# A change to a kernel

A Trainium2 kernel in raw Bass. Each change is traced through the code before it is run; then its result is given, and at the end why.

## The inputs

From the reference program:

~~~python
kernel_name = 'mk_prb_d1_jaxref_r8_855086'
_drawn_inputs = setup_inputs
def setup_inputs(seed: int=0):
    np.random.seed(seed)
    _w = jnp.asarray
    def _L0_attn_setup():
        import jax, jax.numpy as jnp
        import numpy as np
        DIM = 128
        NUM_HEADS = 16
        key = jax.random.key(seed)
        k_x, k_qw, k_qb, k_pw, k_pb = jax.random.split(key, 5)
        x = jax.random.normal(k_x, (2, 256, DIM), dtype=jnp.float32)
        s = 1.0 / np.sqrt(DIM)
        qkv_w = jax.random.uniform(k_qw, (3 * DIM, DIM), minval=-s, maxval=s, dtype=jnp.float32)
        qkv_b = jax.random.uniform(k_qb, (3 * DIM,), minval=-s, maxval=s, dtype=jnp.float32)
        proj_w = jax.random.uniform(k_pw, (DIM, DIM), minval=-s, maxval=s, dtype=jnp.float32)
        proj_b = jax.random.uniform(k_pb, (DIM,), minval=-s, maxval=s, dtype=jnp.float32)
        return {'x': x, 'qkv_w': qkv_w, 'qkv_b': qkv_b, 'proj_w': proj_w, 'proj_b': proj_b}
    _L0_attn_in = _L0_attn_setup()
    def _L0_ffn_setup():
        import jax, jax.numpy as jnp
        import numpy as np
        B, T, D, H, E, TOPK = (2, 256, 128, 512, 8, 2)
        def sq_relu(x):
            return jnp.square(jax.nn.relu(x))
        key = jax.random.key(seed)
        ks = jax.random.split(key, 6)
        s = 0.02
        return {'x': jax.random.normal(ks[0], (B, T, D), dtype=jnp.float32), 'W_router': jax.random.normal(ks[1], (D, E), dtype=jnp.float32) * s, 'W_up': jax.random.normal(ks[2], (E, D, H), dtype=jnp.float32) * s, 'W_down': jax.random.normal(ks[3], (E, H, D), dtype=jnp.float32) * s, 'W_sh_up': jax.random.normal(ks[4], (D, H), dtype=jnp.float32) * s, 'W_sh_down': jax.random.normal(ks[5], (H, D), dtype=jnp.float32) * s}
    _L0_ffn_in = _L0_ffn_setup()
    _d = {'L0_attn_x': _L0_attn_in['x'], 'L0_attn_qkv_w': _L0_attn_in['qkv_w'], 'L0_attn_qkv_b': _L0_attn_in['qkv_b'], 'L0_attn_proj_w': _L0_attn_in['proj_w'], 'L0_attn_proj_b': _L0_attn_in['proj_b'], 'L0_ffn_W_router': _L0_ffn_in['W_router'], 'L0_ffn_W_up': _L0_ffn_in['W_up'], 'L0_ffn_W_down': _L0_ffn_in['W_down'], 'L0_ffn_W_sh_up': _L0_ffn_in['W_sh_up'], 'L0_ffn_W_sh_down': _L0_ffn_in['W_sh_down']}
    _x0 = _d['L0_attn_x']
    _d['L0_attn_x'] = jax.random.normal(jax.random.fold_in(jax.random.key(seed), 1), (16, 256, 128), dtype=_x0.dtype)
    del _x0
    return _d
def setup_inputs(seed=0):
    import zlib
    import numpy as np
    out = dict(_drawn_inputs(seed))
    spreads = {}
    factors = {'L0_ffn_W_router': 3.229, 'L0_ffn_W_up': 3.105, 'L0_ffn_W_down': 2.84}
    for name, (base, spread) in spreads.items():
        noise = np.random.default_rng([zlib.crc32(name.encode()), seed]).standard_normal(out[name].shape)
        drawn = base * np.exp(spread * noise) if base else spread * noise
        out[name] = jnp.asarray(drawn.astype(out[name].dtype))
    for name, factor in factors.items():
        out[name] = (out[name] * factor).astype(out[name].dtype)
    return out
~~~

## The kernel

This version passes the check below. Parts that the changes do not touch are left out, as marked.

~~~python
from contextlib import ExitStack
import concourse.bass as bass
from concourse import mybir
F32 = mybir.dt.float32
F32R = mybir.dt.float32r
I32 = mybir.dt.int32
ALU = mybir.AluOpType
ACT = mybir.ActivationFunctionType
AX_X = mybir.AxisListType.X
P = 128
B, T, D = 16, 256, 128
NH, HD = 16, 8
QUADS, LANES = 4, 4
TT = T // P
TILES = B * TT
E, H = 8, 512
# ... lines 17 to 21 left out
VW = 32
ONE = 2 * HD
CHUNK = 4
CHUNKS = TILES // CHUNK
# ... lines 26 to 32 left out
ROUTED_AT = 8
TURN = {(-2, 3): 1, (-2, 5): 2, (-1, 0): 3, (-1, 2): 4, (-1, 4): 5, (-1, 6): 6, (-1, 7): 7}
ROUTE = {(-2, 2): 0, (-1, 1): 1, (-1, 3): 2, (-1, 4): 3, (-1, 5): 4, (-1, 7): 5, (0, 0): 6, (0, 1): 7}
# ... lines 36 to 41 left out
WIDE = 256
FILL = {(-2, 3): 22, (-1, 0): 16}
def build(nc, x, wqkvT, bqkv, wprojT, bproj, w_router, w_up, w_down, w_sup, w_sdown, slots, results, out):
    with ExitStack() as ctx:
        def sb(name, shape, dt=F32):
            return ctx.enter_context(nc.sbuf_tensor(name, shape, dt))
        def bank(name, n=1):
            return ctx.enter_context(nc.psum_tensor(name, [P, 512 * n], F32))
        def sem(name):
            return ctx.enter_context(nc.semaphore(name))
        X = sb("X", [P, TILES, D])
        xT_hi = sb("xT_hi", [P, B * T], F32R)
        xT_lo = sb("xT_lo", [P, B * T], F32R)
        up_hi = sb("up_hi", [P, H], F32R)
        up_lo = sb("up_lo", [P, H], F32R)
        block_w = sb("block_w", [P, 4, H])
        block_hi = sb("block_hi", [P, 2, H], F32R)
        block_lo = sb("block_lo", [P, 2, H], F32R)
        block_relu = sb("block_relu", [P, 2, 2 * T])
        down_w = sb("down_w", [P, FFNS, HC, D])
        w_hi = sb("w_hi", [P, E + 3 * D], F32R)
        w_lo = sb("w_lo", [P, E + 3 * D], F32R)
        wv_hi, wv_lo = (w[:, E:E + D] for w in (w_hi, w_lo))
# ... lines 65 to 67 left out
        ident = sb("ident", [P, P])
        bias = sb("bias", [P, 2])
        bias_rows = sb("bias_rows", [P, 2 * D])
# ... lines 71 to 84 left out
        gathered = sb("gathered", [P, 2, 2 * TT, D])
        resid = sb("resid", [P, 2, TT * D])
        early = sb("early", [P, EARLY, TT * D])
        later = sb("later", [P, 2, TILES * E])
        same = sb("same", [P, E])
        part_hi = sb("part_hi", [P, 2, 2, T], F32R)
        part_lo = sb("part_lo", [P, 2, 2, T], F32R)
        q_bands = sb("q_bands", [P, BANDS, QUADS, T], F32R)
        k_bands = sb("k_bands", [P, BANDS, QUADS, T], F32R)
        v_ones = sb("v_ones", [P, 2, TT, NH * VW])
        probs = sb("probs", [P, 4, 1024])
        maxes = sb("maxes", [P, 2, TT, LANES, 2])
        max_rows = sb("max_rows", [8, 2, T], F32R)
        out_raw = sb("out_raw", [P, 2, T])
        recips = sb("recips", [P, 2, 2 * TT * LANES])
        attn = sb("attn", [P, TT, D])
# ... lines 101 to 106 stand in the diff
        wst = gathered[:, 1].rearrange("p a d -> p (a d)")[:, 0:3 * D]
        xs = [a.rearrange("p (k d) -> p k d", d=D)[:, 2 * k:2 * k + 2]
# ... lines 109 to 114 stand in the diff
            w = TILES * E
            return down_w[:, LATE:].rearrange("p e c d -> p (e c d)")[:, k * w:k * w + w].rearrange("p (t e) -> p t e", e=E)
        sbank = bank("sbank", 2)
        tbank = bank("tbank", 2)
        obank = bank("obank")
        pbank = bank("pbank")
        wbank = bank("wbank")
        fbank = bank("fbank")
# ... lines 123 to 135 left out
        v_ones_set = sem("v_ones_set")
# ... lines 137 to 140 left out
        bias_in_bank = sem("bias_in_bank")
        bias_ready = sem("bias_ready")
# ... lines 143 to 147 left out
        wqk_split = sem("wqk_split")
        pooled_ready = sem("pooled_ready")
        chunk_turned = sem("chunk_turned")
# ... lines 151 to 156 stand in the diff
        same_ready = sem("same_ready")
        later_ready = sem("later_ready")
        tile_sums_done = sem("tile_sums_done")
# ... lines 160 to 179 left out
        resid_loaded = [sem("resid_loaded0"), sem("resid_loaded1")]
        resid_biased = sem("resid_biased")
        qk_projected = sem("qk_projected")
# ... lines 183 to 189 stand in the diff
        relu_ready = sem("relu_ready")
        hidden0_ready = sem("hidden0_ready")
        hidden1_ready = sem("hidden1_ready")
# ... lines 193 to 198 left out
        values_done = sem("values_done")
# ... lines 200 to 208 left out
        def wait(eng, s, n):
            if n > 0:
                eng.wait_ge(s, n)
# ... lines 212 to 233 left out
        def _(sp):
            xv = x.rearrange("b (t p) d -> p (b t) d", p=P)
            ov = out.rearrange("b (t p) d -> p (b t) d", p=P)
            def tokens(k, t0, t1):
                sp.dma_start(X[:, t0:t1, :], xv[:, t0:t1, :]).then_inc(tokens_loaded[k], 16)
            tokens(0, 0, 4)
            for k, (dst, src) in enumerate(((wst[:], wqkvT), (rows[0:1, 0:384], bqkv), (rows[0:1, 384:512], bproj),
                                            (wrouter[:], w_router))):
                sp.dma_start(dst, src).then_inc(weights_loaded[k], 16)
            tokens(1, 4, 12)
            tokens(2, 12, 20)
            sp.dma_start(rawsh, w_sup).then_inc(shared_up_loaded, 16)
            tokens(3, 20, 26)
            tokens(4, 26, 32)
            sp.dma_start(down_w[:, 0], w_sdown.rearrange("(c p) d -> p c d", p=P)).then_inc(shared_down_loaded, 16)
            rows_of = wprojT.rearrange("(n g q d) c -> n q g d c", n=2, g=2, q=LANES)
            for n in range(2):
                for q in range(LANES):
                    for g in range(2):
                        to = 64 * n + 16 * q + HD * g
                        sp.dma_start(wproj[to:to + HD], rows_of[n, q, g]).then_inc(weights_loaded[4], 16)
            sp.wait_ge(bands_set, 2)
            def residual(b):
                sp.dma_start(resid[:, b % 2, :].rearrange("p (t d) -> p t d", t=TT),
                             xv[:, b * TT:b * TT + TT, :]).then_inc(resid_loaded[b % 2], 16)
            def place(c, dst, src, part):
                sp.dma_start(dst[part::4, c % BANDS, :, :].bitcast(F32), src.bitcast(F32)).then_inc(bands_placed[c % 2], 16)
            def bands(c):
                r = c % 2
                sp.wait_ge(qk_hi_ready, c + 1)
                if c == 1:
                    sp.wait_ge(slots_zeroed, 32)
                wait(sp, scores_T_done, (c - BANDS + 1) * SLOTS)
# ... lines 267 to 270 left out
                sp.wait_ge(qk_lo_ready, c + 1)
                place(c, q_bands, part_lo[:, r, 0, :], 1)
                place(c, k_bands, part_lo[:, r, 1, :], 2)
            def maxima(c, n):
                sp.wait_ge(max_rows_ready, 2 * c + n + 1)
                sp.dma_start(q_bands[TOP::32, c % BANDS, 2 * n:2 * n + 2, :].bitcast(F32),
                             max_rows[:, n, :].bitcast(F32)).then_inc(maxes_placed[n], 16)
            def store(c):
                sp.wait_ge(batch_final, c + 1)
                sp.dma_start(ov[:, c * TT:c * TT + TT, :], X[:, c * TT:c * TT + TT, :]).then_inc(stored, 16)
            def body(b):
# ... lines 282 to 285 left out
                if has_maxima(b):
                    maxima(b + 1, 0)
                    wait(sp, batch_added, b)
# ... lines 289 to 298 left out
            def routed():
                sp.wait_ge(scattered[0], 16 * TILES)
                sp.wait_ge(scattered[1], 16 * TILES)
                def load(q, slot):
                    rows_ = slots[bass.ds(q * 2 * P, 2 * P), :].rearrange("(k p) d -> p k d", p=P)
                    sp.dma_start(xs[slot], rows_).then_inc(pair_loaded[slot], 16)
                def load_next(q, slot):
                    sp.wait_ge(pair_turned, q + 1)
                    load(q + 4, slot)
                    sp.wait_ge(block_lo_ready, q + 1)
                    load_w(q + 4, slot)
                def store_result(q, r):
                    sp.wait_ge(result_ready, q + 1)
                    rows_ = results[bass.ds(q * 2 * P, 2 * P), :].rearrange("(k p) d -> p k d", p=P)
                    sp.dma_start(rows_, ys[:, 2 * r:2 * r + 2, :]).then_inc(result_stored[r], 16)
                for q in range(4):
                    if q == 2:
                        sp.wait_ge(batch_projected, ROUTED_AT)
# ... lines 317 to 320 left out
                with sp.Fori(0, rounds) as i:
# ... lines 322 to 329 left out
            for b in ITERATIONS:
                body(b)
                if b in (1, 2, 4, 5):
                    if b == 4:
                        sp.wait_ge(block_expert_ready, 3)
# ... lines 335 to 340 stand in the diff
                    routed()
            for c in range(len(FINAL), B):
                store(c)
            sp.wait_ge(stored, 16 * B)
        @block.gpsimd
        def _(pool):
            nc.gpsimd.memset(ident[:], 0.0).then_inc(ident_ready, 1)
            pool.wait_ge(ident_ready, 1)
            nc.gpsimd.affine_select(out=ident[:], in_=ident[:], compare_op=ALU.not_equal, fill=1.0, base=0,
                                    pattern=[[-1, P]], channel_multiplier=1).then_inc(ident_ready, 1)
            nc.gpsimd.memset(k_bands[:].bitcast(F32), 1.0).then_inc(bands_set, 1)
            nc.gpsimd.memset(v_ones[:], 0.0).then_inc(v_ones_set, 1)
            pool.wait_ge(v_ones_set, 1)
            nc.gpsimd.memset(v_ones[:].rearrange("p r t (h c) -> p (r t h) c", c=VW)[:, :, ONE:ONE + 1], 1.0).then_inc(v_ones_set, 1)
            def selectors():
                nc.gpsimd.memset(sel, 1.0).then_inc(selectors_ready, 1)
                pool.wait_ge(selectors_ready, 1)
                nc.gpsimd.affine_select(out=sel[:, 0, :], in_=sel[:, 0, :], compare_op=ALU.is_gt, fill=0.0, base=0,
# ... lines 359 to 363 left out
            def add_bias(b):
                pool.wait_ge(resid_loaded[b % 2], 16 * (b // 2 + 1))
                x2 = resid[:, b % 2, :].rearrange("p (t d) -> p t d", t=TT)
                nc.gpsimd.tensor_tensor(x2, x2, bias_rows[:, D:].unsqueeze(1).to_broadcast([P, TT, D]),
                                        ALU.add).then_inc(resid_biased, 1)
# ... lines 369 to 392 left out
            for h in range(2):
                nc.gpsimd.tensor_copy(later[:, h, 0:TILES * E].rearrange("p (t e) -> p t e", e=E),
                                      same[:].unsqueeze(1).to_broadcast([P, TILES, E])).then_inc(later_ready, 1)
                pool.wait_ge(later_ready, 2 * h + 1)
                nc.gpsimd.affine_select(out=later[:, h, 0:TILES * E], in_=later[:, h, 0:TILES * E], compare_op=ALU.is_gt, fill=0.0,
                                        base=-P * h, pattern=[[1, TILES * E]], channel_multiplier=-1).then_inc(later_ready, 1)
# ... lines 399 to 401 left out
            for c in range(CHUNKS - POOLED, CHUNKS):
                for t in range(CHUNK * c, CHUNK * c + CHUNK):
# ... lines 404 to 410 stand in the diff
                    add_bias(b)
                if b == FIRST[0]:
                    pool.wait_ge(places_ready, 2)
                    pool.wait_ge(slots_zeroed, 32)
                if b == ROUTED_AT + 1:
# ... lines 416 to 421 stand in the diff
                        if FIRST <= (b, j) < (ROUTED_AT + 1, 0) and sent < 2 * TILES:
                            if k == 0:
# ... lines 424 to 426 left out
                    if b > ROUTED_AT:
# ... lines 428 to 430 left out
            for n in range(fetched, 4 * B):
                collect(n)
        @block.scalar
        def _(act):
            def high_part(c):
                act.wait_ge(chunk_turned, c + 1)
                nc.scalar.activation(xT_hi[:, 512 * c:512 * c + 512], t_half[c % 2], ACT.Copy).then_inc(xT_hi_ready, 1)
# ... lines 438 to 440 left out
            def standardise(c):
                for t in range(CHUNK * c, CHUNK * c + CHUNK):
                    ins = nc.scalar.activation(X[:, t, :], X[:, t, :], ACT.Identity, bias=norms[:, 2, t:t + 1],
                                               scale=norms[:, 1, t:t + 1])
                ins.then_inc(scaled_ready, 1)
            def prepare(c):
# ... lines 447 to 451 left out
                if c == 3:
                    roots(3, 3 * CHUNK, TILES)
# ... lines 454 to 457 left out
            roots(1, 0, CHUNK)
            high_part(0)
            act.wait_ge(bias_ready, 1)
            def after(b):
                if b == -2:
                    act.wait_ge(bands_set, 2)
                    some, all_ = 2 * QUADS * T, NT * D
                    src = q_bands[:, 1:3].rearrange("p c g t -> p (c g t)").bitcast(F32)
                    dst = slots.rearrange("(p t) d -> p (t d)", p=P)
                    act.dma_start(dst[:, 0:4 * some].rearrange("p (n w) -> p n w", w=some),
                                  src.unsqueeze(1).to_broadcast([P, 4, some])).then_inc(slots_zeroed, 16)
# ... lines 469 to 483 stand in the diff
                for qk in range(2):
                    ins = nc.scalar.activation(part_hi[:, c % 2, qk, :], pbank[:, qk * T:qk * T + T], ACT.Identity,
                                               bias=bias[:, qk:qk + 1])
                ins.then_inc(qk_hi_ready, 1)
            def keep_output(c, n):
                act.wait_ge(values_done, c * QUADS + 2 * n + 2)
                wait(act, out_turned, 2 * (c - 1) + n + 1)
                nc.scalar.activation(out_raw[:, n], obank[:, n * T:n * T + T], ACT.Copy).then_inc(out_kept, 1)
            def keep_maxima(c, n):
                act.wait_ge(maxes_turned, 2 * c + n + 1)
                wait(act, maxes_placed[n], 16 * c)
                a = T * (1 - n)
                nc.scalar.activation(max_rows[:, n, :], wbank[0:8, a:a + T], ACT.Copy).then_inc(max_rows_ready, 1)
            def keep_attn_T(c, with_maxima):
# ... lines 498 to 500 left out
                wait(act, batch_projected, c)
                nc.scalar.activation(attn_T[:], wbank[:, 0:T], ACT.Copy).then_inc(attn_T_ready, 1)
            def relu(c, n):
                act.wait_ge(up_done, 2 * c + n + 1)
                if n == 0:
                    wait(act, hidden1_ready, c)
                else:
                    act.wait_ge(hidden0_ready, c + 1)
                nc.scalar.activation(relu_T[:], fbank[:], ACT.Relu).then_inc(relu_ready, 1)
            def square(c):
                act.wait_ge(relu_ready, 2 * c + 1)
                wait(act, batch_projected, c)
                nc.scalar.activation(hidden_T[:, 0:2, :].rearrange("p c m -> p (c m)"), relu_T[:], ACT.Square).then_inc(hidden0_ready, 1)
            def body(b):
                F, A, N, Q = has_end(b), has_values(b), has_maxima(b), has_projections(b)
                for j in range(SLOTS):
                    if A:
                        act.wait_ge(scores_T_done, b * SLOTS + j + 1)
                        wait(act, values_done, b * QUADS + j // 2 - 1)
                        nc.scalar.activation(probs[:, j % 4, :], tbank[:], ACT.Exp, scale=SCALE).then_inc(exps_ready, 1)
# ... lines 521 to 533 left out
                    if j == 4 and F:
                        keep_attn_T(b - 1, N)
                    if j == 4 and N:
# ... lines 537 to 542 stand in the diff
                    act.wait_ge(s, n)
            def step(p, i, c):
                if has(p + 1):
                    act.wait_ge(block_w_loaded[(c + 1) % 4], i * 16 + ((c + 1) // 4 + 1) * 16)
                    wait_any(block_up_done, p * 2)
                    nc.scalar.activation(block_hi[:, (c + 1) % 2, :], block_w[:, (c + 1) % 4, :], ACT.Copy).then_inc(block_hi_ready, 1)
                if has(p):
                    for k in range(2):
                        act.wait_ge(block_up_done, p * 2 + (k + 1))
                        wait_any(block_squared, p * 2 + (k - 1))
                        nc.scalar.activation(block_relu[:, k, :], (t_half, (wbank[:], fbank[:]))[c % 2][k], ACT.Relu).then_inc(block_relu_ready, 1)
                if has(p + 1):
                    act.wait_ge(pair_turned, p + 2)
                    nc.scalar.activation(pair_hi[:].rearrange("p k d -> p (k d)"), s_half[0][:, 0:2 * P],
                                         ACT.Copy).then_inc(pair_hi_ready, 1)
                if has(p - 1):
# ... lines 559 to 561 left out
                    nc.scalar.activation(ys[:, 2 * r:2 * r + 2, :].rearrange("p k d -> p (k d)"), pbank[:, 0:2 * D],
                                         ACT.Copy).then_inc(result_ready, 1)
            for b in ITERATIONS:
# ... lines 565 to 570 stand in the diff
            chain = [0]
            def link(ins):
                chain[0] += 1
                ins.then_inc(dve_link, 1)
                dve.wait_ge(dve_link, chain[0])
            def statistics(t0, t1):
# ... lines 577 to 584 left out
                nc.vector.tensor_scalar(norms[:, 0, t0:t1], mean_var[:, t0:t1, 1], EPS, None, ALU.add).then_inc(variances_ready, 1)
# ... lines 586 to 601 left out
            def low_part(c):
                dve.wait_ge(xT_hi_ready, c + 1)
                cols = slice(512 * c, 512 * c + 512)
# ... lines 605 to 639 left out
            nc.vector.tensor_copy(bias_rows[:], wbank[:, 128:384]).then_inc(bias_ready, 1)
# ... lines 641 to 644 left out
            nc.vector.tensor_tensor(w_lo[:, 0:E], wrouter[:], w_hi[:, 0:E].bitcast(F32), ALU.subtract).then_inc(wrouter_split, 1)
            dve.wait_ge(ident_ready, 2)
            nc.vector.tensor_reduce(same[:], ident[:].rearrange("p (k e) -> p e k", e=E), AX_X, ALU.add).then_inc(same_ready, 1)
            dve.wait_ge(tokens_loaded[1], 16)
            statistics(CHUNK, 3 * CHUNK)
            Xf = X[:].rearrange("p t d -> p (t d)")
            def bc(ap):
                return ap.unsqueeze(2).to_broadcast([P, TILES, E])
            ends = tile_counts[:, 3, :]
            def choose(j):
                p, work, rest = table(0), table(3), table(4)
                wt = rank[:].unsqueeze(1).to_broadcast([P, TILES, E])
# ... lines 657 to 660 left out
                def first(k):
                    link(nc.vector.tensor_reduce(chosen_rows[:, 2, :], work, AX_X, ALU.max))
                    link(nc.vector.tensor_tensor(table(1 + k), work, bc(chosen_rows[:, 2, :]), ALU.is_equal))
# ... lines 664 to 670 stand in the diff
                if j == 2:
                    best(0, p)
                if j == 3:
                    first(0)
                if j == 4:
                    link(nc.vector.tensor_scalar(rest, table(1), -2.0, None, ALU.mult))
                    link(nc.vector.tensor_tensor(rest, rest, p, ALU.add))
                if j == 5:
                    best(1, rest)
                if j == 6:
                    first(1)
                    nc.vector.tensor_tensor(table(5), table(1), table(2), ALU.add).then_inc(chosen_ready, 1)
                if j == 7:
                    link(nc.vector.tensor_tensor(chosen_rows[:, 2, :], chosen_rows[:, 0, :], chosen_rows[:, 1, :], ALU.add))
                    link(nc.vector.tensor_scalar(chosen_rows[:, 2, :], chosen_rows[:, 2, :], 1e-6, None, ALU.add))
# ... lines 686 to 688 left out
            def place(j):
# ... lines 690 to 711 left out
                if j == 4:
# ... lines 713 to 717 left out
                    nc.vector.tensor_scalar(block_down[:], block_expert[:], 1.0, float(H), ALU.add, ALU.mult).then_inc(block_expert_ready, 1)
                    nc.vector.tensor_scalar(block_up[:], block_expert[:], float(P), None, ALU.mult).then_inc(block_expert_ready, 1)
            def low_qk(c):
                dve.wait_ge(qk_hi_ready, c + 1)
                for qk in range(2):
                    ins = nc.vector.scalar_tensor_tensor(
                        out=part_lo[:, c % 2, qk, :], in0=pbank[:, qk * T:qk * T + T], scalar=bias[:, qk:qk + 1],
                        in1=part_hi[:, c % 2, qk, :].bitcast(F32), op0=ALU.add, op1=ALU.subtract)
                ins.then_inc(qk_lo_ready, 1)
            def row_maxima(c, j):
                g, pair = j // 2, j % 2
                dve.wait_ge(scores_done, c * SLOTS + j + 1)
                wait(dve, maxes_turned, 2 * (c - 1) + g // 2 + 1)
                nc.vector.tensor_reduce(maxes[:, g // 2, :, 2 * pair:2 * pair + 2, g % 2].rearrange("p t q -> p q t"),
                                        sbank[:].rearrange("p (q t k) -> p q t k", q=2, t=TT), AX_X, ALU.max,
                                        negate=True).then_inc(maxes_ready, 1)
            def hidden1(c):
                dve.wait_ge(relu_ready, 2 * c + 2)
# ... lines 736 to 748 stand in the diff
                m = wbank[:, 0:TT * P].rearrange("p (t q c) -> p t q c", t=TT, q=LANES)
                nc.vector.reciprocal(recips[:, n, :].rearrange("p (t q g) -> p t q g", t=TT, q=LANES), m[:, :, :, ONE::HD]).then_inc(recips_ready, 1)
                dve.wait_ge(recips_ready, 2 * c + n + 1)
                for t in range(TT):
                    ins = nc.vector.tensor_tensor(
                        attn[:, t, 64 * n:64 * n + 64].rearrange("p (q g d) -> p q g d", q=LANES, g=2),
                        m[:, t, :, 0:ONE].rearrange("p q (g d) -> p q g d", g=2),
                        recips[:, n, :].rearrange("p (t q g) -> p t q g", t=TT, q=LANES)[:, t].unsqueeze(3).to_broadcast([P, LANES, 2, HD]),
                        ALU.mult)
                ins.then_inc(attn_ready, 1)
            def add_batch(c):
# ... lines 760 to 763 left out
                nc.vector.tensor_tensor(early[:, c, :] if c < EARLY else Xf[:, c * TT * D:(c + 1) * TT * D], fbank[:, 0:T], resid[:, c % 2, :],
                                        ALU.add).then_inc(batch_added, 1)
            def first_expert(c):
                dve.wait_ge(batch_added, c + 1)
                dve.wait_ge(rows_gathered[c % 2], (c // 2 + 1) * 64)
                for t in range(TT):
                    o = X[:, c * TT + t, :]
                    nc.vector.scalar_tensor_tensor(out=o, in0=gathered[:, c % 2, t, :], scalar=chosen_rows[:, 0, c * TT + t:c * TT + t + 1],
                                                   in1=early[:, c, t * D:t * D + D] if c < EARLY else o, op0=ALU.mult, op1=ALU.add).then_inc(first_expert_added, 1)
            def second_expert(c):
                dve.wait_ge(first_expert_added, (c + 1) * TT)
# ... lines 775 to 779 left out
            def body(b):
                F, A, N, Q = has_end(b), has_values(b), has_maxima(b), has_projections(b)
                for j in range(SLOTS):
                    if (b, j) in TURN:
                        prepare(TURN[b, j])
                    for k in CHOOSE.get((b, j), ()):
# ... lines 786 to 788 left out
                    if N:
# ... lines 790 to 794 left out
                    if j == 2 and Q:
                        low_qk(b + 2)
                    if j == 3 and F:
# ... lines 798 to 805 stand in the diff
                        add_batch(b - 1)
            def wait_any(s, n):
                if not isinstance(n, int) or n > 0:
                    dve.wait_ge(s, n)
            def step(p, i, c):
                if has(p + 1):
                    dve.wait_ge(block_hi_ready, p + 2)
                    nc.vector.tensor_tensor(block_lo[:, (c + 1) % 2, :], block_w[:, (c + 1) % 4, :],
                                            block_hi[:, (c + 1) % 2, :].bitcast(F32), ALU.subtract).then_inc(block_lo_ready, 1)
                if has(p):
                    for k in range(2):
# ... lines 817 to 819 left out
                        nc.vector.tensor_tensor(hr[:, c % 2, 2 * k:2 * k + 2, :].rearrange("p c m -> p (c m)"), block_relu[:, k, :],
                                                block_relu[:, k, :], ALU.mult).then_inc(block_squared, 1)
# ... lines 822 to 836 left out
        def _(pe):
            def three(o, lh, ll, rh, rl):
                nc.tensor.matmul(o, lh, rl, start=True, stop=False)
                nc.tensor.matmul(o, ll, rh, start=False, stop=False)
                return nc.tensor.matmul(o, lh, rh, start=False, stop=True)
            def transposed(c):
                if c == 0:
                    pe.wait_ge(tokens_ready, 1)
                elif c < CHUNKS - POOLED:
                    pe.wait_ge(scaled_ready, c)
                else:
                    pe.wait_ge(pooled_ready, c + 1 - (CHUNKS - POOLED))
                wait(pe, xT_lo_ready, c - 1)
                for t in range(CHUNK):
                    ins = nc.tensor.transpose(t_half[c % 2][:, t * P:t * P + P], X[:, CHUNK * c + t, :], ident[:])
                ins.then_inc(chunk_turned, 1)
# ... lines 853 to 865 stand in the diff
            for qk in range(2):
                a = 1024 + D * qk
                nc.tensor.matmul(wbank[:, qk:qk + 1], rows[0:1, a:a + D], rows[0:1, 512:513], start=True, stop=True)
            nc.tensor.matmul(wbank[:, 128:384], rows[0:1, 512:640], rows[0:1, 256:512],
                             start=True, stop=True).then_inc(bias_in_bank, 1)
            fill(6)
            transposed(0)
            fill(7)
            pe.wait_ge(wqk_split, 1)
            chosen = table(5).rearrange("p t e -> p (t e)")
            def sum_tiles():
                pe.wait_ge(chosen_ready, 1)
                pe.wait_ge(selectors_ready, 4)
                for h in range(2):
                    ins = nc.tensor.matmul(fbank[:, h * P:h * P + P], chosen[:, h * P:h * P + P], sel[:, 1, :], start=True, stop=True)
                ins.then_inc(tile_sums_done, 1)
            def count():
                pe.wait_ge(tile_sums_kept, 1)
                pe.wait_ge(later_ready, 4)
                n = TILES * E
                nc.tensor.matmul(fbank[:, 0:n], sel[:, 0, :], chosen, start=True, stop=False)
                for h in range(2):
                    nc.tensor.matmul(fbank[:, 0:n], tile_sums[:, h, :], later[:, h, 0:n], start=False, stop=h == 1)
                for h in range(2):
                    ins = nc.tensor.matmul(fbank[:, n:n + E], tile_sums[:, h, :], same[:], start=h == 0, stop=h == 1)
                ins.then_inc(counted, 1)
            def tokens_T(c):
                cols = slice(c * T, c * T + T)
# ... lines 894 to 913 stand in the diff
                    if c == 0:
                        pe.wait_ge(counts_kept, 1)
                else:
                    pe.wait_ge(relu_ready, 2 * c + 1)
                for k in range(2):
                    w = slice((2 * n + k) * P, (2 * n + k + 1) * P)
                    ins = three(fbank[:, k * T:k * T + T], up_hi[:, w], up_lo[:, w], *tokens_T(c))
                ins.then_inc(up_done, 1)
            def down_and_project(c, t):
                pe.wait_ge(hidden0_ready, c + 1)
                pe.wait_ge(hidden1_ready, c + 1)
                o, s = fbank[:, t * D:t * D + D], slice(t * P, t * P + P)
# ... lines 926 to 929 left out
                if t == TT - 1:
                    ins.then_inc(batch_projected, 1)
            def turn(c, n):
                pe.wait_ge(out_kept, 2 * c + n + 1)
                for t in range(TT):
                    ins = nc.tensor.transpose(wbank[:, t * P:t * P + P], out_raw[:, n, t * P:t * P + P], ident[:])
                ins.then_inc(out_turned, 1)
            def turn_maxima(c, n):
                pe.wait_ge(maxes_ready, c * SLOTS + 4 * n + 4)
                for t in range(TT):
                    a = T * (1 - n) + t * P
                    ins = nc.tensor.transpose(wbank[0:8, a:a + P], maxes[:, n, t].rearrange("p q g -> p (q g)"), ident[:])
                ins.then_inc(maxes_turned, 1)
            def turn_attn(c):
                pe.wait_ge(attn_ready, 2 * c + 2)
                for t in range(TT):
                    ins = nc.tensor.transpose(wbank[:, t * P:t * P + P], attn[:, t, :], ident[:])
                ins.then_inc(attn_turned, 1)
            def values(c, g):
# ... lines 949 to 954 stand in the diff
                for kt in range(TT):
                    for q in range(LANES):
                        e = probs[:, (2 * g + 1 - q // 2) % 4, (2 * (q % 2) + kt) * T:(2 * (q % 2) + kt + 1) * T]
                        at, n = (4 * g + q) * VW - HD * (g % 2), g // 2
                        ins = nc.tensor.matmul(obank[32 * q:32 * q + 32, n * T:n * T + T], v_ones[:, c % 2, kt, at:at + VW], e,
                                               start=kt == 0 and g % 2 == 0, stop=kt == 1 and g % 2 == 1)
                ins.then_inc(values_done, 1)
            def scores(b, j):
                N, A = has_maxima(b), has_values(b)
                g, pair = j // 2, j % 2
                r, r1 = b % BANDS, (b + 1) % BANDS
                if N:
                    if j == 0:
                        pe.wait_ge(bands_placed[(b + 1) % 2], 96 * ((b + 1) // 2 + 1))
                    wait(pe, maxes_ready, (b + 1) * SLOTS + j)
                if A:
# ... lines 971 to 974 left out
                    wait(pe, exps_ready, b * SLOTS + j)
# ... lines 976 to 991 left out
            def body(b):
                F, A, N, Q = has_end(b), has_values(b), has_maxima(b), has_projections(b)
                for j in range(SLOTS):
                    if b == -1 and j == 0:
                        pe.wait_ge(v_ones_set, 2)
                        pe.wait_ge(weights_loaded[4], 16 * NH)
# ... lines 998 to 1001 left out
                    if j == 0:
                        if A:
                            wait(pe, attn_ready, 2 * b - 1)
# ... lines 1005 to 1024 left out
                            turn(b - 1, 1)
                        if A:
                            values(b, 0)
# ... lines 1028 to 1035 stand in the diff
                        if N:
                            if b == 0:
                                pe.wait_ge(max_rows_ready, 2)
# ... lines 1039 to 1043 left out
                    if j == 6 and A:
                        if F:
                            pe.wait_ge(attn_T_ready, b)
                        if N:
                            pe.wait_ge(max_rows_ready, 2 * b + 3)
                        turn(b, 0)
# ... lines 1050 to 1056 stand in the diff
                        route(ROUTE[b, j])
            def wait_any(s, n):
                if not isinstance(n, int) or n > 0:
# ... lines 1060 to 1062 left out
            def step(p, i, c):
                if has(p):
# ... lines 1065 to 1068 left out
                    for m in range(HC):
                        o = (t_half, (wbank[:], fbank[:]))[c % 2][m // 2][:, m % 2 * T:m % 2 * T + T]
                        w = slice(m * P, m * P + P)
                        ins = three(o, block_hi[:, c % 2, w], block_lo[:, c % 2, w], xh, xl)
                        if m % 2:
                            ins.then_inc(block_up_done, 1)
                if has(p + 1):
                    pe.wait_ge(pair_loaded[(c + 1) % 4], i * 16 + ((c + 1) // 4 + 1) * 16)
                    for k in range(2):
                        ins = nc.tensor.transpose(s_half[0][:, k * P:k * P + P], xs[(c + 1) % 4][:, k, :], ident[:])
                    ins.then_inc(pair_turned, 1)
                if has(p - 1):
# ... lines 1081 to 1083 left out
                    for k in range(2):
                        for m in range(HC):
                            ins = nc.tensor.matmul(pbank[:, k * D:k * D + D], hr[:, (c - 1) % 2, m, k * P:k * P + P],
                                                   Dnf[:, bass.ds(at + m * D, D)], start=m == 0, stop=m == HC - 1)
                    ins.then_inc(pair_down_done, 1)
                if has(p + 1):
                    pe.reg_load(experts[(c - 1) % 2], block_down[0:1, bass.ds(p + 1, 1)])
            def routed():
# ... lines 1092 to 1098 stand in the diff
                pe.wait_ge(block_expert_ready, 2)
                pe.wait_ge(down_loaded, 16 * E)
                steps(step, pe)
                pe.wait_ge(result_ready, PAIRS)
            for b in ITERATIONS:
                body(b)
                if b == -1:
                    pe.wait_ge(xT_lo_ready, CHUNKS)
                if b == ROUTED_AT:
# ... lines 1108 to 1127 left out
~~~

## The check

Each version is built for the chip and then run in the instruction-level simulator with its race detector on. The run must end, and the outputs must be finite and agree with the reference within bounds. A version can fail by a data race, a semaphore race, a deadlock, NaN or inf, wrong values, a read of memory that it has not written, or a refusal by the build. The simulator fills memory that was never written with NaN and refuses most reads of bytes that still belong to an earlier tile.

## Change 1, to the kernel above

~~~diff
--- before.py
+++ after.py
@@ -101,6 +101,7 @@
         attn_T = sb("attn_T", [P, T])
         relu_T = sb("relu_T", [P, 2 * T])
         hidden_T = sb("hidden_T", [P, HC, T])
+        v_late = sb("v_late", [P, B - 10, TT * (E + D)])
         rows = probs[0:1].rearrange("p a b -> p (a b)")
         sel = gathered[:, 0, 0:2, :]
         rawsh = out_raw[:].rearrange("p n t -> p (n t)")
@@ -109,6 +110,15 @@
               for a in (gathered[:, 1].rearrange("p a d -> p (a d)"), relu_T[:]) for k in range(2)]
         hr = probs[:, 0:2].rearrange("p r (c m) -> p r c m", c=HC)
         ys = gathered[:, 0]
+        def v_home(c):
+            w = TT * (E + D)
+            if c < 7:
+                a = block_w[:].rearrange("p r h -> p (r h)")[:, c * w:c * w + w]
+            elif c < 10:
+                a = block_relu[:].rearrange("p r h -> p (r h)")[:, (c - 7) * w:(c - 6) * w]
+            else:
+                a = v_late[:, c - 10, :]
+            return a.rearrange("p (t w) -> p t w", t=TT)
         tile_sums = gathered[:, 0, 2:4, :]
         counts = down_w[:, LATE:].rearrange("p e c d -> p (e c d)")[:, 6 * TILES * E:7 * TILES * E + E]
         def table(k):
@@ -151,6 +161,7 @@
         xT_hi_ready = sem("xT_hi_ready")
         xT_lo_ready = sem("xT_lo_ready")
         logits_ready = sem("logits_ready")
+        v_kept = sem("v_kept")
         exp_logits_ready = sem("exp_logits_ready")
         dve_link = sem("dve_link")
         selectors_ready = sem("selectors_ready")
@@ -183,7 +194,6 @@
         qk_hi_ready = sem("qk_hi_ready")
         qk_lo_ready = sem("qk_lo_ready")
         bands_placed = [sem("bands_placed0"), sem("bands_placed1")]
-        v_projected = sem("v_projected")
         v_ready = sem("v_ready")
         attn_turned = sem("attn_turned")
         attn_T_ready = sem("attn_T_ready")
@@ -335,6 +345,7 @@
                     for e in {1: range(2), 2: range(2, 4), 4: range(4, 6), 5: range(6, 8)}[b]:
                         sp.dma_start(down_w[:, e + 1], w_down[e].rearrange("(c p) d -> p c d", p=P)).then_inc(down_loaded, 16)
                 if b == 6:
+                    sp.wait_ge(v_ready, 7)
                     for q in range(4):
                         load_w(q, q)
                 if b == ROUTED_AT:
@@ -404,7 +415,17 @@
                     ins = nc.gpsimd.tensor_scalar(X[:, t, :], X[:, t, :], mean_var[:, t, 0:1], norms[:, 1, t:t + 1],
                                                   ALU.subtract, ALU.mult)
                 ins.then_inc(pooled_ready, 1)
+            def keep_values(c):
+                pool.wait_ge(v_kept, c + 1)
+                wait(pool, values_done, (c - 1) * QUADS)
+                nc.gpsimd.tensor_tensor(
+                    v_ones[:, c % 2, :, :].rearrange("p t (h c) -> p t h c", c=VW)[:, :, :, 0:HD],
+                    v_home(c)[:, :, E:].rearrange("p t (h d) -> p t h d", d=HD),
+                    bias_rows[:, 0:D].rearrange("p (h d) -> p h d", d=HD).unsqueeze(1).to_broadcast([P, TT, NH, HD]),
+                    ALU.add).then_inc(v_ready, 1)
             pool.wait_ge(bias_ready, 1)
+            pool.wait_ge(v_ones_set, 2)
+            keep_values(0)
             sent, fetched = 0, 0
             for b in range(B):
                 if b < 2:
@@ -416,6 +437,8 @@
                     for r in range(2):
                         pool.wait_ge(result_stored[r], 16 * ((PAIRS + 1 - r) // 2))
                 for j in range(SLOTS):
+                    if j == 2 and b + 1 < B:
+                        keep_values(b + 1)
                     if b > 1 and j == 3:
                         add_bias(b)
                     for k in range(SHARE[j]):
@@ -469,15 +492,22 @@
                     act.dma_start(dst[:, 4 * some:], src[:, 0:all_ - 4 * some]).then_inc(slots_zeroed, 16)
             def routing(b, j):
                 if (b, j) == (0, 2):
-                    act.wait_ge(logits_ready, CHUNKS)
-                    nc.scalar.activation(table(0).rearrange("p t e -> p (t e)"), fbank[:, 0:TILES * E], ACT.Exp,
-                                         scale=-1.0).then_inc(exp_logits_ready, 1)
+                    act.wait_ge(v_kept, B)
+                    for c0, c1, a in ((0, 7, block_w), (7, 10, block_relu), (10, B, v_late)):
+                        n = (c1 - c0) * TT
+                        a = a[:].rearrange("p r h -> p (r h)")[:, 0:n * (E + D)].rearrange("p (t w) -> p t w", t=n)
+                        nc.scalar.activation(table(0)[:, c0 * TT:c1 * TT, :], a[:, :, 0:E], ACT.Exp, scale=-1.0).then_inc(exp_logits_ready, 1)
                 if (b, j) == (1, 0):
                     act.wait_ge(tile_sums_done, 1)
                     nc.scalar.activation(tile_sums.rearrange("p h d -> p (h d)"), fbank[:, 0:2 * P], ACT.Copy).then_inc(tile_sums_kept, 1)
                 if (b, j) == (1, 1):
                     act.wait_ge(counted, 1)
                     nc.scalar.activation(counts, fbank[:, 0:TILES * E + E], ACT.Copy).then_inc(counts_kept, 1)
+            def keep_route(c):
+                for h, b in enumerate((fbank, obank)):
+                    act.wait_ge(logits_ready, 2 * c + h + 1)
+                    nc.scalar.activation(v_home(2 * c + h), b[:].rearrange("p (t w) -> p t w", t=TT)[:, :, 0:E + D],
+                                         ACT.Copy).then_inc(v_kept, 1)
             def high_qk(c):
                 act.wait_ge(qk_projected, c + 1)
                 wait(act, bands_placed[c % 2], 96 * (c // 2))
@@ -537,6 +567,8 @@
                         keep_maxima(b + 1, 0)
                     if (b, j) in TURN:
                         prepare(TURN[b, j])
+                    if (b, j) in ROUTE:
+                        keep_route(ROUTE[b, j])
                     routing(b, j)
             def wait_any(s, n):
                 if not isinstance(n, int) or n > 0:
@@ -565,6 +597,7 @@
                 body(b)
                 after(b)
                 if b == ROUTED_AT:
+                    act.wait_ge(v_ready, 10)
                     steps(step, act)
         @block.vector
         def _(dve):
@@ -664,7 +697,7 @@
                 if j == 0:
                     for e in range(E):
                         nc.vector.memset(rank[:, e:e + 1], float(E - e))
-                    dve.wait_ge(exp_logits_ready, 1)
+                    dve.wait_ge(exp_logits_ready, 3)
                     link(nc.vector.tensor_scalar(p, p, 1.0, None, ALU.add))
                 if j == 1:
                     link(nc.vector.reciprocal(p, p))
@@ -736,13 +769,6 @@
                 wait(dve, batch_projected, c)
                 nc.vector.tensor_tensor(hidden_T[:, 2:4, :].rearrange("p c m -> p (c m)"), relu_T[:], relu_T[:],
                                         ALU.mult).then_inc(hidden1_ready, 1)
-            def keep_values(c):
-                dve.wait_ge(v_projected, c + 1)
-                nc.vector.tensor_tensor(
-                    v_ones[:, c % 2, :, :].rearrange("p t (h c) -> p t h c", c=VW)[:, :, :, 0:HD],
-                    pbank[:, 0:2 * D].rearrange("p (t h d) -> p t h d", t=TT, d=HD),
-                    bias_rows[:, 0:D].rearrange("p (h d) -> p h d", d=HD).unsqueeze(1).to_broadcast([P, TT, NH, HD]),
-                    ALU.add).then_inc(v_ready, 1)
             def normalise(c, n):
                 dve.wait_ge(out_turned, 2 * c + n + 1)
                 wait(dve, attn_turned, c)
@@ -798,8 +824,6 @@
                         normalise(b - 1, 1)
                     if j == 4 and F:
                         hidden1(b - 1)
-                    if j == 5 and N:
-                        keep_values(b + 1)
                     if j == 6 and A:
                         normalise(b, 0)
                     if j == 7 and F:
@@ -853,13 +877,16 @@
             def route(c):
                 pe.wait_ge(wrouter_split, 1)
                 pe.wait_ge(xT_lo_ready, c + 1)
-                for t in range(CHUNK * c, CHUNK * c + CHUNK):
-                    cols = slice(t * P, t * P + P)
-                    ins = three(fbank[:, t * E:t * E + WIDE], xT_hi[:, cols], xT_lo[:, cols], w_hi[:, 0:WIDE], w_lo[:, 0:WIDE])
-                ins.then_inc(logits_ready, 1)
-            def fill(n):
+                for h, b in enumerate((fbank, obank)):
+                    wait(pe, v_kept, 2 * c + h - 1)
+                    for t in range(TT):
+                        a = (2 * c + h) * T + t * P
+                        cols = slice(a, a + P)
+                        ins = three(b[:, t * WIDE:t * WIDE + WIDE], xT_hi[:, cols], xT_lo[:, cols], w_hi[:, 0:WIDE], w_lo[:, 0:WIDE])
+                    ins.then_inc(logits_ready, 1)
+            def fill(n, to=obank):
                 for _ in range(n):
-                    nc.tensor.matmul(obank[:, 0:P], ident[:], ident[:], start=True, stop=True)
+                    nc.tensor.matmul(to[:, 0:P], ident[:], ident[:], start=True, stop=True)
             pe.wait_ge(ident_ready, 2)
             fill(11)
             pe.wait_ge(bias_spread, 1)
@@ -894,20 +921,10 @@
                 return xT_hi[:, cols], xT_lo[:, cols]
             def project(c):
                 pe.wait_ge(xT_lo_ready, c // 2 + 1)
-                wait(pe, v_ready, c - 1)
+                wait(pe, qk_lo_ready, c)
                 for qk in range(2):
                     ins = three(pbank[:, qk * T:qk * T + T], wqk_hi[:, qk, :], wqk_lo[:, qk, :], *tokens_T(c))
                 ins.then_inc(qk_projected, 1)
-            def project_values(c):
-                if c + 1 < B:
-                    pe.wait_ge(qk_lo_ready, c + 2)
-                else:
-                    pe.wait_ge(v_ready, c)
-                h, l = tokens_T(c)
-                for t in range(TT):
-                    s = slice(t * P, t * P + P)
-                    ins = three(pbank[:, t * D:t * D + D], h[:, s], l[:, s], wv_hi, wv_lo)
-                ins.then_inc(v_projected, 1)
             def up(c, n):
                 if n == 0:
                     wait(pe, batch_added, c)
@@ -949,6 +966,8 @@
                 pe.wait_ge(exps_ready, c * SLOTS + 2 * g + 2)
                 if g == 0:
                     pe.wait_ge(v_ready, c + 1)
+                    if c == 0:
+                        pe.wait_ge(v_kept, B)
                     wait(pe, out_kept, 2 * c)
                 if g == 2:
                     pe.wait_ge(out_kept, 2 * c + 1)
@@ -1028,8 +1047,6 @@
                     if j == 3:
                         if F:
                             up(b - 1, 1)
-                        if N:
-                            project_values(b + 1)
                     if j == 4:
                         if F:
                             turn_attn(b - 1)
@@ -1050,7 +1067,9 @@
                         values(b, 2)
                     if j == 7 and F:
                         down_and_project(b - 1, 1)
-                    fill(FILL.get((b, j), 0))
+                    if (b, j) in FILL:
+                        pe.wait_ge(bias_ready, 1)
+                        fill(FILL[b, j], wbank)
                     if (b, j) in TURN:
                         transposed(TURN[b, j])
                     if (b, j) in ROUTE:
@@ -1092,7 +1111,6 @@
                 pe.wait_ge(maxes_ready, (ROUTED_AT + 2) * SLOTS)
                 pe.wait_ge(exps_ready, (ROUTED_AT + 1) * SLOTS)
                 pe.wait_ge(qk_lo_ready, ROUTED_AT + 3)
-                pe.wait_ge(v_ready, ROUTED_AT + 2)
                 pe.wait_ge(attn_ready, 2 * ROUTED_AT + 1)
                 pe.wait_ge(max_rows_ready, 2 * ROUTED_AT + 3)
                 pe.wait_ge(batch_added, ROUTED_AT)
~~~

### Trace

1. Hunks in order.
   - SBUF adds `v_late` [P, 6, 272].
   - `v_home(c)` lays 272 floats per batch into `block_w` (c<7), `block_relu` (7–9) or `v_late` (10–15).
   - Semaphore `v_kept` is added and `v_projected` removed.
   - SP waits `v_ready` 7 before the first `load_w`.
   - `keep_values` moves from Vector to GpSimd, at j==2 with one early call.
   - ACT `routing` at (0,2) becomes three Exp pieces, and `keep_route` is new. ACT waits `v_ready` 10 before `steps`.
   - Vector waits `exp_logits_ready` 3 and loses its `keep_values`.
   - PE `route` uses `fbank` and `obank`. Loop `fill` moves to `wbank`. `project` waits `qk_lo_ready`. `project_values` goes. `values(0,0)` waits `v_kept` 16. `routed` loses a `v_ready` wait.

2. Shapes. w = 2·(8+128) = 272.
   - `block_w` has 4·512 = 2048 floats, and seven batches need 1904. `block_relu` has 1024, and three need 816. `v_late` has exactly six.
   - The Exp views give n = 14, 6 and 12 tiles, and 14·136 = 1904, 6·136 = 816, 12·136 = 1632. `table(0)` rows 0–13, 14–19 and 20–31 cover all 32 tiles.
   - The token order of `v_home(c)[t]` is tile 2c+t, and `route` takes columns (2c+h)·256 + t·128. These agree.

3. Matmul content. Each `three` writes 256 columns at 0 or 256 of one 2 KiB bank. Columns 0–7 are logits, and 8–135 are the product with `wv`, since `wv_hi` is `w[:, E:E + D]`.
   - Is `wv` split by then? The earlier `route` already read `w_hi[:, 0:WIDE]` and `w_lo[:, 0:WIDE]` under the same waits, so that read is not new.
   - The t=1 `start` clears the bits of the whole bank, but the t=0 group has ended, and the Trainium skill's PSUM page says only bits are cleared, not data. No partial sum is lost.

4. `fbank`/`obank` handshake. `route(0)` waits nothing on either bank; `logits_ready` goes to 1, then 2. `route(1)` waits `v_kept` 1 and 2, which are the ACT reads of the same banks. `route(7)` waits 13 and 14.
   - Do the setup fills into `obank` collide? They run on PE before `route(0)`, and ACT reads `obank` only after `logits_ready` 2.
   - The next `obank` user is `values(0,0)`, which waits `v_kept` 16. The next `fbank` users are `sum_tiles` (after `chosen_ready`, hence after all Exp pieces), `count` and `up`. All come after the copies.

5. Loop fills into `wbank`. Vector reads the bias columns from `wbank`. The fill waits `bias_ready` 1, the increment on the `bias_rows` copy. The copy of columns 0:2 into `bias` is in left-out lines; ACT waits for `bias_ready` 1 ahead of its loop, where `high_qk` uses `bias`, which fits that copy coming earlier. Later `wbank` writes, `turn_maxima` onward, are PE work after the fills. No conflict appears in the printed lines.

6. Could ACT now deadlock, since `keep_route` holds it until PE ends the slot?
   - (-2,2): `route(0)` needs `xT_lo_ready` 1, from `low_part(0)` after ACT `high_part(0)`, which is issued before the loop.
   - (-1,1) uses chunk 1, turned at (-2,3). (-1,3) uses chunk 2, turned at (-2,5). (0,1) uses chunk 7, turned at (-1,7).
   - ACT calls `prepare` before `keep_route` in a slot, and PE calls `transposed` before `route`. At (-1,7), `transposed(7)` feeds `prepare(7)`, then `route(5)` feeds `keep_route(5)`.
   - The body of `prepare` is partly left out, but every route is at least two slots after its turn.

7. `values(0,0)` waits `v_kept` 16, which needs `route(7)` on the same PE queue at (0,1). The call sits just above `if j == 3`, alongside `turn(b - 1, 1)`, and `values(b, 2)` is at j==6. Its `exps_ready` 2 also suits j==2. The line naming that j is left out, but these place it after `route(7)`.
   - ACT at (0,0) and (0,1) issues the Exp before `keep_route`, and `scores` precede `route` on PE. So `v_kept` reaches 16.

8. GpSimd `keep_values`. Operands are all SBUF; the form is the same [P,2,16,8] add, with `v_home` replacing the PSUM input. GpSimd cannot read PSUM, and it no longer needs to.
   - First trip: `bias_ready` 1, `v_ones_set` 2 and `v_kept` 1.
   - For c it waits `values_done` 4(c−1), so batches through c−2 are finished, and c−2 was the last reader of `v_ones[c % 2]`.
   - c=2 waits 4; c=15 waits 56, i.e. batches 0–13.
   - PE `values(c)` waits `v_ready` c+1.

9. Cycle through GpSimd? At pool iteration b it waits for `values(b-1)`, whose last group should run near the start of PE iteration b. PE iteration b itself needs `v_ready` b+1, given in pool iteration b−1. For b=9 the pool first waits `result_stored`, but `keep_values(9)` was at b=8, so PE has what batch 9 needs. `keep_values(10)` follows the routed part, before PE reaches batch 10.

10. Overwrites of the homes.
   - `load_w(q, q)` writes `block_w` at b==6, after `v_ready` 7 covers batches 0–6. `keep_values(6)` needs `values_done` 20 and sits at pool b=5, so SP's wait is reachable.
   - ACT's Exp reads of `block_w` are ordered too: `exp_logits_ready` → Vector choice → `block_expert_ready`, awaited by SP at b==4.
   - `block_relu` is first rewritten in ACT `steps`, after `v_ready` 10. That count comes at pool b=8 with `values_done` 32, reached within PE iteration 8, so it does not depend on `steps`.

11. `pbank`. Removed waits: the `v_ready` ones in `project` and `routed`, which protected Vector's read of value products there. Those products no longer use `pbank`.
   - `project(c)` now waits `qk_lo_ready` c. `low_qk(c-1)` itself waits `qk_hi_ready`, so both readers are done. For c=0 there is no earlier `pbank` projection.
   - `routed` keeps `qk_lo_ready` 11, which covers batch 10, the last projection before it.

12. Semaphores. `v_kept` and `exp_logits_ready` are incremented only by ACT, `logits_ready` only by PE, and `v_ready` only by GpSimd. Counts reach 16, 3, 16 and 16. No two engines share one.

13. Space. `v_late` adds 6528 bytes per partition. Several shapes are left out, so no total can be formed; the printed tensors suggest room below the roughly 208 KiB usable, without proof.

14. Weighing. No printed line yields a fault. The riskiest new access is the reuse of `block_w`/`block_relu` as value homes, closed by `sp.wait_ge(v_ready, 7)` and `act.wait_ge(v_ready, 10)`. Residual risk lies in unprinted aliases, the bias copy and space. The forecast is a pass.

Verdict before the run: it passes the check (chance of passing: 77 in 100).

### Result

The version passed the check. It also gave the right result on a Trainium2 chip.

## Why change 1 passed

A near version failed with a data race:

~~~text
PsumBankConflict: PSUM bank conflict (core 0): DVE READ(wbank) and the earlier PE WRITE(wbank) both use PSUM bank 6, partitions 0-31, and nothing orders them: the earlier instruction is PE instruction #31 and engine DVE is only synchronized with PE instructions through #24.
Prior Instruction I-3712 :  PE Matmult out=[dt.float32@wbank_set+384:[[512, 128], [1, 128]]] in=[dt.float32@ident_set:[[128, 128], [1, 128]], dt.float32@ident_set:[[128, 128], [1, 128]]] start_tensor_calc=True stop_tensor_calc=True tile_size=(128, 128) tile_position=(0, 0) 
[cut]
~~~

From that version to this one:

~~~diff
--- before.py
+++ after.py
@@ -885,7 +885,7 @@
                         ins = three(b[:, t * WIDE:t * WIDE + WIDE], xT_hi[:, cols], xT_lo[:, cols], w_hi[:, 0:WIDE], w_lo[:, 0:WIDE])
                     ins.then_inc(logits_ready, 1)
-            def fill(n):
+            def fill(n, to=obank):
                 for _ in range(n):
-                    nc.tensor.matmul(wbank[:, 384:512], ident[:], ident[:], start=True, stop=True)
+                    nc.tensor.matmul(to[:, 0:P], ident[:], ident[:], start=True, stop=True)
             pe.wait_ge(ident_ready, 2)
             fill(11)
@@ -1068,5 +1068,7 @@
                     if j == 7 and F:
                         down_and_project(b - 1, 1)
-                    fill(FILL.get((b, j), 0))
+                    if (b, j) in FILL:
+                        pe.wait_ge(bias_ready, 1)
+                        fill(FILL[b, j], wbank)
                     if (b, j) in TURN:
                         transposed(TURN[b, j])
~~~

It holds because the `fill` matmuls never share a bank with an unordered reader. Two places could break.

During setup, `fill(6)` and `fill(7)` follow the matmul that increments `bias_in_bank`, and `fill(7)` can run while Vector copies the bias out of `wbank`. There `fill(n, to=obank)` writes `obank`, whose first reader, `keep_route`, waits `logits_ready`, issued after the setup fills.

In the loop, `obank` carries routing products that ScalarE reads, and the fills at (-2,3) and (-1,0) come after `route(0)` at (-2,2). They therefore go to `wbank`, behind `pe.wait_ge(bias_ready, 1)`, which the `bias_rows` copy increments.

The near version sent every fill to `wbank[:, 384:512]` with no such wait. Its message names a PE write of `wbank_set+384` with `ident` for both operands, which is that line, against a DVE read of `wbank`. Vector was synchronised with PE through #24, and the write was #31. The read is likely the bias copy; the message, as cut here, does not print the DVE instruction.

Columns 384:512 are disjoint from 128:384, but the Trainium skill's PSUM page says a bank and quadrant collide at any address, as the message does. No run shown here leaves the loop fills in `obank` once `keep_route` reads it.

The trace in hindsight. The forecast was right. Steps 4 and 5 decided it: setup fills precede `route(0)` in `obank`, and the loop fills wait `bias_ready` before `wbank`. The near version shows that this placement was a live risk.



Step 7 inferred the slot of `values(b, 0)` from left-out lines. At (0,0) or (0,1) its wait for `v_kept` 16 would precede `route(7)` on PE, so the pass, which had no deadlock, settles it. Steps 5 and 6 rested on the unseen copy into `bias` and the unseen body of `prepare`. Step 13's "suggest room" was a guess, and the build settles the space.

To carry over. When filler matmuls move to another PSUM bank, check every other engine's read of that whole bank, not just its columns, at each place the filler is issued, setup and loop separately, and find the wait that orders each.
